# A change to a kernel

A Trainium2 kernel in Tile for eight cores. Each change is traced through the code before it is run; then its result is given, and at the end why.

## The inputs

From the reference program:

~~~python
kernel_name = 'mk_flamingo_gated_d1_seqx_r8_f839dc'
~~~

The reference program's inputs, by name, type and shape, before any split over the cores:

~~~text
x: bfloat16 [128, 64, 128]
ctx_1024: bfloat16 [128, 64, 128]
g_xattn: bfloat16 [1]
g_ffn: bfloat16 [1]
L0_xattn_Wq: bfloat16 [128, 128]
L0_xattn_bq: bfloat16 [128]
L0_xattn_Wk: bfloat16 [128, 128]
L0_xattn_bk: bfloat16 [128]
L0_xattn_Wv: bfloat16 [128, 128]
L0_xattn_bv: bfloat16 [128]
L0_xattn_Wo: bfloat16 [128, 128]
L0_xattn_bo: bfloat16 [128]
L0_ffn_gate_w: bfloat16 [8, 128]
L0_ffn_gate_b: bfloat16 [8]
L0_ffn_w0: bfloat16 [8, 256, 128]
L0_ffn_b0: bfloat16 [8, 256]
L0_ffn_w1: bfloat16 [8, 256, 128]
L0_ffn_b1: bfloat16 [8, 256]
L0_ffn_w2: bfloat16 [8, 128, 256]
L0_ffn_b2: bfloat16 [8, 128]
~~~

## The kernel

This version passes the check below.

~~~python
import numpy as np
import ml_dtypes
from contextlib import ExitStack
from concourse import mybir
F32 = mybir.dt.float32
F32R = mybir.dt.float32r
F16 = mybir.dt.float16
BF = mybir.dt.bfloat16
I32 = mybir.dt.int32
U32 = mybir.dt.uint32
ACT = mybir.ActivationFunctionType
ALU = mybir.AluOpType
AX = mybir.AxisListType
ENG = mybir.EngineType
NPBF = ml_dtypes.bfloat16
SCALE = 8.0 ** -0.5
SHIFT = 9.0
S_MAX = 19.8
N2_MAX = (S_MAX / SCALE) ** 2
def input_shard_spec():
    a = ("core_a", "core_b", "hbm")
    return {"x": (a, None, None), "ctx_1024": (a, None, None)}
def _consts():
    f = np.arange(128)
    d = f % 8
    inv = 1.0 / 10000.0 ** (np.arange(0, 8, 2, dtype=np.float64) / 8)
    th = inv[d % 4]
    sgn = np.where(d < 4, -1.0, 1.0)
    s = np.arange(64)
    cosk = np.cos(th[:, None] * s[None, :])
    sink = sgn[:, None] * np.sin(th[:, None] * s[None, :])
    mask = ((f[:, None] % 32) // 8 == np.arange(4)[None, :]).astype(np.float32)
    iota = np.tile(np.arange(8, dtype=np.float32), (128, 1))
    f32c = np.concatenate([cosk, sink, mask, iota], axis=1).astype(np.float32)
    ident = np.eye(128, dtype=np.float32)
    blk = (f[:, None] // 8 == np.arange(16)[None, :]).astype(np.float32)
    b16c = np.concatenate([ident, blk], axis=1)
    esel = np.zeros((8, 8, 128), np.float32)
    for e in range(8):
        esel[e, e, :] = 1.0
    return f32c, b16c.astype(NPBF), esel.reshape(8, 1024).astype(np.float16)
def kernel(tc, ins, outs):
    nc = tc.nc
    f32c, b16c, eselc = _consts()
    d_f32c = nc.inline_tensor(f32c, name="c_f32")
    d_b16c = nc.inline_tensor(b16c, name="c_b16")
    d_esel = nc.inline_tensor(eselc, name="c_esel")
    out = outs[0]
    with ExitStack() as st:
        cst = st.enter_context(tc.sbuf_pool(name="cst", bufs=1))
        wk0 = st.enter_context(tc.sbuf_pool(name="wk", bufs=2))
        gd0 = st.enter_context(tc.sbuf_pool(name="gd", bufs=2))
        class _Cur:
            pool = wk0
            def tile(self, *a, **k):
                return self.pool.tile(*a, **k)
        wk = _Cur()
        pp = st.enter_context(tc.psum_pool(name="pp", bufs=2))
        st.enter_context(tc.manual_schedule(engines={ENG.PE, ENG.Activation, ENG.DVE, ENG.Pool, ENG.SP}))
        V, A, P_, T_ = nc.vector, nc.scalar, nc.gpsimd, nc.tensor
        def big(name):
            return pp.tile([128, 2, 512], F32, name=name, tag="big", bufs=2)
        def mt(name, shape=(128, 512), dt=F32):
            return pp.tile(list(shape), dt, name=name, tag="m", bufs=4)
        def flat(t):
            return t[:].rearrange("p a b -> p (a b)")
        xd = ins["x"][:].rearrange("b s d -> (b s) d").rearrange("(h p j) d -> h p (j d)", h=2, p=128)
        x_sb = [cst.tile([128, 4, 128], BF, name=f"x{h}") for h in range(2)]
        wn = cst.tile([128, 4, 128], BF, name="wn")
        cb = cst.tile([128, 144], BF, name="cb")
        cf = cst.tile([128, 140], F32, name="cf")
        ctxT = cst.tile([128, 1024], BF, name="ctxT")
        brow = cst.tile([1, 4, 128], BF, name="brow")
        gs = cst.tile([128, 2], BF, name="gs")
        w0T = cst.tile([128, 2048], BF, name="w0T")
        w1T = cst.tile([128, 2048], BF, name="w1T")
        w2T = cst.tile([128, 2, 1024], BF, name="w2T")
        gw = cst.tile([8, 129], BF, name="gw")
        b2 = cst.tile([8, 128], BF, name="b2")
        esel = cst.tile([8, 8, 128], F16, name="esel")
        nc.sync.dma_start(out=flat(x_sb[0]), in_=xd[0])
        A.dma_start(out=cb[:], in_=d_b16c[:])
        nc.sync.dma_start_transpose(out=ctxT[:].unsqueeze(1), in_=ins["ctx_1024"][:].rearrange("b s d -> (b s) d"))
        A.dma_start(out=wn[:, 1], in_=ins["L0_xattn_Wk"][:])
        A.dma_start(out=wn[:, 0], in_=ins["L0_xattn_Wq"][:])
        nc.sync.dma_start(out=cf[:], in_=d_f32c[:])
        for i, n in enumerate(("bq", "bk", "bv", "bo")):
            (P_ if i < 2 else nc.sync).dma_start(out=brow[:, i], in_=ins["L0_xattn_" + n][:].unsqueeze(0))
        P_.dma_start(out=gs[:, 0:1], in_=ins["g_xattn"][:].unsqueeze(0).to_broadcast([128, 1]))
        nc.sync.dma_start(out=flat(x_sb[1]), in_=xd[1])
        nc.sync.dma_start(out=wn[:, 2], in_=ins["L0_xattn_Wv"][:])
        nc.sync.dma_start(out=wn[:, 3], in_=ins["L0_xattn_Wo"][:])
        nc.sync.dma_start_transpose(out=w1T[:].unsqueeze(1), in_=ins["L0_ffn_w1"][:].rearrange("e h d -> (e h) d"))
        nc.sync.dma_start_transpose(out=w0T[:].unsqueeze(1), in_=ins["L0_ffn_w0"][:].rearrange("e h d -> (e h) d"))
        wB = [cst.tile([128, 2048], BF, name=f"wB{i}") for i in range(2)]
        wrow = nc.dram_tensor("wrow", [2, 2048], BF)
        nc.sync.dma_start(out=wrow[1:2, :], in_=w1T[0:1, :])
        nc.sync.dma_start_transpose(out=w2T[:], in_=ins["L0_ffn_w2"][:].rearrange("e d h -> (e d) h"))
        nc.sync.dma_start(out=wrow[0:1, :], in_=w0T[0:1, :])
        nc.sync.dma_start(out=wB[1][:], in_=wrow[1:2, :].to_broadcast([128, 2048]))
        nc.sync.dma_start(out=wB[0][:], in_=wrow[0:1, :].to_broadcast([128, 2048]))
        P_.dma_start(out=gs[:, 1:2], in_=ins["g_ffn"][:].unsqueeze(0).to_broadcast([128, 1]))
        nc.sync.dma_start(out=gw[:, :128], in_=ins["L0_ffn_gate_w"][:])
        nc.sync.dma_start(out=gw[:, 128:129], in_=ins["L0_ffn_gate_b"][:].unsqueeze(1))
        nc.sync.dma_start(out=b2[:], in_=ins["L0_ffn_b2"][:])
        nc.sync.dma_start(out=esel[:].rearrange("p a b -> p (a b)"), in_=d_esel[:])
        cosk, sink = cf[:, 0:64], cf[:, 64:128]
        maskc = cf[:, 128:132]
        iota8 = cf[:, 132:140].unsqueeze(1).to_broadcast([128, 4, 8])
        idb = cb[:, 0:128]
        blk = cb[:, 128:144]
        nhalf = cst.tile([128, 4], F32, name="nhalf")
        P_.memset(nhalf[:], -0.5)
        orow = cst.tile([1, 128], BF, name="orow")
        P_.memset(orow[:], 1.0)
        vbr = [cst.tile([128, 4, 8, 2, 17], F16, name=f"vbr{h}") for h in range(2)]
        zrow = cst.tile([1, 512], BF, name="zrow")
        ones2 = cst.tile([128, 128], F32, name="ones2")
        woq = cst.tile([128, 4, 128], BF, name="woq")
        cq = cst.tile([128, 2, 4, 8, 16], F32, name="cq")
        idh = cst.tile([128, 128], F16, name="idh")
        idf = cst.tile([128, 128], F32, name="idf")
        tg = cst.tile([128, 2], F32, name="tg")
        htg = cst.tile([128, 2], F32, name="htg")
        shift = cst.tile([128, 1], F32, name="shift")
        V.memset(shift[:], -SHIFT)
        warm = cst.tile([128, 1], F32, name="warm")
        A.activation(out=warm[:], in_=shift[:], func=ACT.Tanh)
        def pool_prep0():
            for h in range(2):
                P_.memset(vbr[h][:].rearrange("p a b c d -> p (a b c d)"), 0.0)
                for c in range(2):
                    P_.memset(vbr[h][64 * c:64 * c + 64, :, :, c, 16].rearrange("p a b -> p (a b)"), 1.0)
            P_.memset(ones2[:], 1.0)
        def pool_prep2():
            P_.memset(woq[:].rearrange("p a b -> p (a b)"), 0.0)
            P_.memset(zrow[:], 0.0)
            P_.tensor_copy(out=idf[:], in_=idb)
        def pool_woq():
            for c in range(2):
                for hp in range(2):
                    dst = woq[:, c * 2 + hp].rearrange("p (i c d) -> p i c d", c=2, d=8)[:, :, c]
                    src = wn[:, 3].rearrange("p (i u d) -> p i u d", u=2, d=8)[:, :, hp]
                    P_.tensor_copy(out=dst, in_=src)
        wT = cst.tile([128, 4, 128], BF, name="wT")
        wrT = cst.tile([128, 2, 128], BF, name="wrT")
        woz = cst.tile([128, 4, 128], BF, name="woz")
        bias = cst.tile([128, 4], F32, name="bias")
        bob = cst.tile([128, 128], F32, name="bob")
        xb = [cst.tile([128, 4, 128], F32, name=f"xb{h}") for h in range(2)]
        bvc = cst.tile([128, 1], BF, name="bvc")
        gT = cst.tile([128, 8], F32, name="gT")
        ghl = cst.tile([128, 16], F16, name="ghl")
        w0p = cst.tile([128, 2048], F16, name="w0p")
        w1p = cst.tile([128, 2048], F16, name="w1p")
        def swap(dst, src, pre):
            s_ = src.rearrange(f"p {pre}(h t r) -> p {pre}h t r", t=2, r=4)
            d_ = dst.rearrange(f"p {pre}(h t r) -> p {pre}h t r", t=2, r=4)
            return [(d_[..., 0, :], s_[..., 1, :]), (d_[..., 1, :], s_[..., 0, :])]
        def wprep():
            wps = mt("wps", (128, 4, 128), BF)
            for i in range(2):
                T_.transpose(wps[:, i], wn[:, i], idb)
            A.activation(out=wT[:, 0:2], in_=wps[:, 0:2], func=ACT.Copy)
            for t in range(2):
                s_ = wps[:, 0:2].rearrange("p a (h t r) -> p (a h) t r", t=2, r=4)
                d_ = wrT[:].rearrange("p a (h t r) -> p (a h) t r", t=2, r=4)
                V.tensor_copy(out=d_[:, :, t], in_=s_[:, :, 1 - t])
        def bprep():
            br = cst.tile([1, 2, 128], BF, name="br")
            for t in range(2):
                s_ = brow[:, 0:2].rearrange("p a (h t r) -> p (a h) t r", t=2, r=4)
                d_ = br[:].rearrange("p a (h t r) -> p (a h) t r", t=2, r=4)
                V.tensor_copy(out=d_[:, :, t], in_=s_[:, :, 1 - t])
            H[0]["br"] = br
        def bprep2():
            br = H[0]["br"]
            bps = mt("bps", (128, 5))
            for i in range(2):
                T_.matmul(bps[:, i:i + 1], lhsT=brow[:, i], rhs=orow[:, 0:1], start=True, stop=True)
                T_.matmul(bps[:, 2 + i:3 + i], lhsT=br[:, i], rhs=orow[:, 0:1], start=True, stop=True)
            T_.matmul(bps[:, 4:5], lhsT=brow[:, 2], rhs=orow[:, 0:1], start=True, stop=True)
            V.tensor_copy(out=bias[:], in_=bps[:, 0:4])
            V.tensor_copy(out=bvc[:], in_=bps[:, 4:5])
        def wvprep():
            wps = mt("wpsv", (128, 128), BF)
            T_.transpose(wps[:], wn[:, 2], idb)
            A.activation(out=wT[:, 2], in_=wps[:], func=ACT.Copy)
        def woprep():
            wps = mt("wpso", (128, 5, 128), BF)
            for i in range(4):
                T_.transpose(wps[:, i], woq[:, i], idb)
            T_.transpose(wps[:, 4], wn[:, 3], idb)
            A.activation(out=flat(woz), in_=wps[:, 0:4].rearrange("p a b -> p (a b)"), func=ACT.Copy)
            A.activation(out=wT[:, 3], in_=wps[:, 4], func=ACT.Copy)
            bop = mt("bop", (128, 128))
            T_.matmul(bop[:], lhsT=orow[:], rhs=brow[:, 3], start=True, stop=False)
            T_.matmul(bop[:], lhsT=bvc[:].to_broadcast([128, 128]), rhs=wT[:, 3], start=False, stop=True)
            A.activation(out=bob[:], in_=bop[:], func=ACT.Copy, scale=tg[:, 0:1])
        def xbias(h):
                P_.tensor_tensor(out=xb[h][:], in0=x_sb[h][:], in1=bob[:].unsqueeze(1).to_broadcast([128, 4, 128]), op=ALU.add)
        def gprep():
            gf = cst.tile([8, 128], F32, name="gf")
            gwl = cst.tile([8, 1], F32, name="gwl")
            V.tensor_copy(out=gwl[:], in_=gw[:, 0:1])
            V.tensor_scalar(out=gf[:, 1:128], in0=gw[:, 1:128], scalar1=gwl[:], scalar2=None, op0=ALU.subtract)
            V.tensor_copy(out=gf[:, 0:1], in_=gw[:, 128:129])
            gps = mt("gps", (128, 8))
            T_.transpose(gps[:], gf[:], idf[0:8, 0:8])
            V.tensor_copy(out=gT[:], in_=gps[:])
            V.tensor_copy(out=ghl[:, 0:8], in_=gT[:])
            V.tensor_tensor(out=ghl[:, 8:16], in0=gT[:], in1=ghl[:, 0:8], op=ALU.subtract)
            A.activation(out=tg[:, 1:2], in_=gs[:, 1:2], func=ACT.Tanh)
            V.tensor_scalar(out=htg[:, 0:1], in0=tg[:, 1:2], scalar1=0.5, scalar2=None, op0=ALU.mult)
            V.tensor_scalar(out=htg[:, 1:2], in0=tg[:, 1:2], scalar1=-0.5, scalar2=None, op0=ALU.mult)
        def fold(i):
            src_, dst_ = (w0T, w1T)[i], (w0p, w1p)[i]
            for k in range(2):
                sl = slice(1024 * k, 1024 * k + 1024)
                P_.tensor_tensor(out=dst_[:, sl], in0=src_[:, sl], in1=wB[i][:, sl], op=ALU.subtract)
        def fold_b(i):
            P_.dma_start(out=(w0p, w1p)[i][0:1, :], in_=ins[("L0_ffn_b0", "L0_ffn_b1")[i]][:].rearrange("e h -> (e h)").unsqueeze(0))
        def ln_stats(src, name):
            stt = wk.tile([128, 4, 6], F32, name="stt" + name)
            mv = wk.tile([128, 4, 2], F32, name="mv" + name)
            for j in range(4):
                V.bn_stats(out=stt[:, j], in_=src[:, j])
            for j in range(4):
                V.bn_aggr(out=mv[:, j], in_=stt[:, j])
            ve = wk.tile([128, 4], F32, name="ve" + name)
            rs = wk.tile([128, 4], F32, name="rs" + name)
            V.tensor_scalar(out=ve[:], in0=mv[:, :, 1], scalar1=1e-5, scalar2=None, op0=ALU.add)
            P_.tensor_tensor(out=rs[:], in0=ve[:], in1=nhalf[:], op=ALU.pow)
            return mv, rs
        def ln_apply(st_, src, dst, engs):
            mv, rs = st_
            nm = wk.tile([128, 4], F32, name="nm")
            V.scalar_tensor_tensor(out=nm[:], in0=mv[:, :, 0], scalar=-1.0, in1=rs[:], op0=ALU.mult, op1=ALU.mult)
            for j in range(4):
                e_ = engs[j]
                if e_ is A:
                    A.activation(out=dst[:, j], in_=src[:, j], func=ACT.Identity, scale=rs[:, j:j + 1], bias=nm[:, j:j + 1])
                else:
                    e_.tensor_scalar(out=dst[:, j], in0=src[:, j], scalar1=rs[:, j:j + 1], scalar2=nm[:, j:j + 1], op0=ALU.mult, op1=ALU.add)
        H = [dict(), dict()]
        def ln_a(h):
            H[h]["lna"] = ln_stats(x_sb[h], "a")
        def ln_a2(h, engs):
            H[h]["xn"] = wk.tile([128, 4, 128], F16, name="xn")
            ln_apply(H[h]["lna"], x_sb[h], H[h]["xn"], engs)
        def xt_a(h):
            xps = mt("xps", (128, 4, 128), F16)
            for j in range(4):
                T_.transpose(xps[:, j], H[h]["xn"][:, j], idh[:])
            H[h]["xnT"] = wk.tile([128, 512], F16, name="xnT")
            A.activation(out=H[h]["xnT"][:], in_=flat(xps), func=ACT.Copy)
        def proj(h, i):
            rhs = H[h]["xnT"][:] if i == 0 else ctxT[:, 512 * h:512 * h + 512]
            pa, pb = mt("pa"), mt("pb")
            T_.matmul(pa[:], lhsT=wT[:, i], rhs=rhs, start=True, stop=True)
            T_.matmul(pb[:], lhsT=wrT[:, i], rhs=rhs, start=True, stop=True)
            H[h]["pab", i] = (pa, pb)
            if i == 0:
                sq = wk.tile([128, 512], BF, name="sqq")
                A.activation(out=sq[:], in_=pa[:], func=ACT.Square, bias=bias[:, 0:1])
                H[h]["sqq"] = sq
        def rope(h, i):
            pa, pb = H[h]["pab", i]
            t1 = wk.tile([128, 512], F16, name="t1")
            t2 = wk.tile([128, 512], F16, name="t2")
            if i == 0:
                v = lambda a: a
                ct, sn = [cq[:, t].rearrange("p j b u -> p (j b u)") for t in range(2)]
            else:
                v = lambda a: a.rearrange("p (b s) -> p b s", s=64)
                ct, sn = [t.unsqueeze(1).to_broadcast([128, 8, 64]) for t in (cosk, sink)]
            V.scalar_tensor_tensor(out=v(t1[:]), in0=v(pa[:]), scalar=bias[:, i:i + 1], in1=ct, op0=ALU.add, op1=ALU.mult)
            V.scalar_tensor_tensor(out=v(t2[:]), in0=v(pb[:]), scalar=bias[:, 2 + i:3 + i], in1=sn, op0=ALU.add, op1=ALU.mult)
            r = wk.tile([128, 512], F16, name="rqk"[0:1] + "qk"[i])
            V.tensor_tensor(out=r[:], in0=t1[:], in1=t2[:], op=ALU.add)
            if i == 1:
                km = wk.tile([128, 8], F32, name="km")
                kh = wk.tile([128, 8], F16, name="kh")
                V.tensor_reduce(out=km[:], in_=v(r[:]), axis=AX.X, op=ALU.add)
                P_.tensor_scalar(out=kh[:], in0=km[:], scalar1=1.0 / 64, scalar2=0.0, op0=ALU.mult, op1=ALU.add)
                rc = wk.tile([128, 512], F16, name="rc")
                P_.tensor_tensor(out=v(rc[:]), in0=v(r[:]), in1=kh[:].unsqueeze(2).to_broadcast([128, 8, 64]), op=ALU.subtract)
                r = rc
            H[h]["qk"[i]] = r
        def masks(h):
            q = H[h]["q"]
            qbd = wk.tile([128, 4, 512], F16, name="qbd")
            for j in range(4):
                if j == 3:
                    A.activation(out=qbd[:, j], in_=q[:], func=ACT.Copy, scale=maskc[:, j:j + 1])
                else:
                    V.tensor_scalar(out=qbd[:, j], in0=q[:], scalar1=maskc[:, j:j + 1], scalar2=None, op0=ALU.mult)
            H[h]["qbd"] = qbd
        def kguard(h):
            sq = wk.tile([128, 512], BF, name="sqk")
            A.activation(out=sq[:], in_=H[h]["k"][:], func=ACT.Square)
            nk = mt("nk", (16, 512))
            T_.matmul(nk[:], lhsT=blk, rhs=sq[:], start=True, stop=True)
            H[h]["nk"] = wk.tile([16, 8], F32, name="nkm")
            V.tensor_reduce(out=H[h]["nk"][:], in_=nk[:].rearrange("p (b s) -> p b s", s=64), axis=AX.X, op=ALU.max)
        def masks(h):
            q = H[h]["q"]
            qbd = wk.tile([128, 4, 512], F16, name="qbd")
            for j in range(4):
                if h == 1:
                    P_.tensor_scalar(out=qbd[:, j], in0=q[:], scalar1=maskc[:, j:j + 1], scalar2=0.0, op0=ALU.mult, op1=ALU.add)
                elif j == 3:
                    A.activation(out=qbd[:, j], in_=q[:], func=ACT.Copy, scale=maskc[:, j:j + 1])
                else:
                    V.tensor_scalar(out=qbd[:, j], in0=q[:], scalar1=maskc[:, j:j + 1], scalar2=None, op0=ALU.mult)
            H[h]["qbd"] = qbd
        flag = cst.tile([128, 1], I32, name="flag")
        safe = [cst.tile([128, 1], F32, name=f"safe{h}") for h in range(2)]
        cnt0 = cst.tile([128, 1], F32, name="cnt0")
        def qguard(h):
            nq = mt("nq", (16, 512))
            T_.matmul(nq[:], lhsT=blk, rhs=H[h]["sqq"][:], start=True, stop=True)
            nqm = wk.tile([16, 8], F32, name="nqm")
            V.tensor_reduce(out=nqm[:], in_=nq[:].rearrange("p (j b u) -> p b j u", j=4, b=8), axis=AX.XY, op=ALU.max)
            H[h]["nq"] = nqm
        def guard(h):
            nqm = H[h]["nq"]
            pr = wk.tile([16, 8], F32, name="pr")
            V.tensor_tensor(out=pr[:], in0=nqm[:], in1=H[h]["nk"][:], op=ALU.mult)
            pm = wk.tile([16, 1], F32, name="pm")
            V.tensor_reduce(out=pm[:], in_=pr[:], axis=AX.X, op=ALU.max)
            bd = wk.tile([16, 1], F32, name="bd")
            V.tensor_scalar(out=bd[:], in0=pm[:], scalar1=N2_MAX, scalar2=None, op0=ALU.is_gt)
            cps = mt("cps", (128, 1))
            T_.matmul(cps[:], lhsT=ones2[0:16, :], rhs=bd[:], start=True, stop=True)
            V.tensor_scalar(out=safe[h][:], in0=cps[:], scalar1=0.5, scalar2=SCALE, op0=ALU.is_lt, op1=ALU.mult)
            if h == 0:
                V.tensor_copy(out=cnt0[:], in_=cps[:])
            else:
                V.tensor_scalar(out=flag[:], in0=cps[:], scalar1=cnt0[:], scalar2=None, op0=ALU.add)
        def vproj(h):
            cT = ctxT[:, 512 * h:512 * h + 512]
            vps = mt("vps", (128, 4, 128))
            for p in range(4):
                for c in range(2):
                    T_.matmul(vps[64 * c:64 * c + 64, p], lhsT=cT[:, 256 * c + 64 * p:256 * c + 64 * p + 64], rhs=wT[:, 2],
                              start=True, stop=True)
            for c in range(2):
                s_ = slice(64 * c, 64 * c + 64)
                A.activation(out=vbr[h][s_, :, :, c, 0:16].rearrange("p a b d -> p (a b) d"),
                             in_=vps[s_].rearrange("p a (b d) -> p (a b) d", d=16), func=ACT.Copy, scale=tg[s_, 0:1])
        def qk_mm(h, u, rr, more=None):
            S = big("S")
            for r in range(2):
                for pi in range(2):
                    for c in range(2):
                        b = 4 * c + 2 * u + pi
                        R = slice(64 * rr + 32 * r, 64 * rr + 32 * r + 32)
                        rhs = H[h]["qbd"][R].rearrange("p s (j b u) -> p s j b u", j=4, b=8)[:, :, :, b]
                        o_ = S[64 * c:64 * c + 64, r, 256 * pi:256 * pi + 256].rearrange("p (s j u) -> p s j u", s=4, j=4)
                        T_.matmul(o_, lhsT=H[h]["k"][R, 64 * b:64 * b + 64], rhs=rhs, start=True, stop=more is None,
                                  skip_group_check=more is not None, tile_position=(64 * rr + 32 * r, 64 * c))
                    if more is not None:
                        more(S, r, pi)
            return S
        def expo(S, scale, bias_):
            P = wk.tile([128, 2, 2, 4, 64], F16, name="P", bufs=3)
            A.activation(out=P[:].rearrange("p r a s q -> p (r a s q)"), in_=flat(S), func=ACT.Exp, scale=scale, bias=bias_)
            return P
        def av(h, u, rr, P, os_):
            for pi in range(2):
                for r in range(2):
                    for sl in range(2):
                        i = 4 * rr + 2 * r + sl
                        T_.matmul(os_[pi][:, i], lhsT=P[:, r, pi, 2 * sl:2 * sl + 2].rearrange("p h q -> p (h q)"),
                                  rhs=vbr[h][:, 2 * u + pi, i].rearrange("p c d -> p (c d)"), start=True, stop=True)
        def norm(o):
            ov = o[:].rearrange("p i (c d) -> p (i c) d", c=2)
            rl = wk.tile([128, 16], F32, name="rl")
            V.reciprocal(out=rl[:], in_=ov[:, :, 16])
            a = wk.tile([128, 16, 8], F16, name="Ah", bufs=3)
            for hp in range(2):
                s_ = slice(64 * hp, 64 * hp + 64)
                V.tensor_tensor(out=a[s_], in0=ov[s_, :, 8 * hp:8 * hp + 8], in1=rl[s_].unsqueeze(2).to_broadcast([64, 16, 8]), op=ALU.mult)
            return a
        def tr(h, u, as_):
            tp = mt("tp", (128, 2, 128), F16)
            for pi in range(2):
                T_.transpose(tp[:, pi], as_[pi][:].rearrange("p a d -> p (a d)"), idh[:])
            A.activation(out=H[h]["T"][:, :, 2 * u:2 * u + 2], in_=tp[:].rearrange("p b (a u) -> p a b u", u=16), func=ACT.Copy)
        def x1_(h):
            xp = mt("xp", (128, 4, 128))
            for j in range(4):
                for hp in range(2):
                    for c in range(2):
                        T_.matmul(xp[64 * c:64 * c + 64, j], lhsT=H[h]["T"][:, hp * 4 + j].rearrange("p b u -> p (b u)"),
                                  rhs=woz[:, c * 2 + hp], start=(hp == 0), stop=(hp == 1), skip_group_check=True)
            V.tensor_tensor(out=flat(H[h]["x1"]), in0=flat(xp), in1=flat(xb[h]), op=ALU.add)
        def guarded(h):
            q, k = H[h]["q"], H[h]["k"]
            qs = wk.tile([128, 8, 4, 16], F16, name="t1")
            V.tensor_copy(out=qs[:], in_=q[:].rearrange("p (j b u) -> p b j u", j=4, b=8))
            kbd = wk.tile([128, 4, 512], F16, name="kbd", bufs=1)
            for j in range(4):
                V.tensor_scalar(out=kbd[:, j], in0=k[:], scalar1=maskc[:, j:j + 1], scalar2=None, op0=ALU.mult)
            cbo = wk.tile([128, 128], F32, name="cbo", bufs=1)
            V.memset(cbo[:], 0.0)
            for c in range(2):
                V.memset(cbo[64 * c:64 * c + 64, 64 * c:64 * c + 64], 1.0)
            idr = wk.tile([128, 64], F32, name="idr", bufs=1)
            V.tensor_tensor(out=idr[:], in0=idf[:, 0:64], in1=idf[:, 64:128], op=ALU.add)
            for u in range(2):
                os_ = [mt("og", (128, 8, 34)) for _ in range(2)]
                for rr in range(2):
                    M = big("M")
                    for r in range(2):
                        for pi in range(2):
                            for c in range(2):
                                b = 4 * c + 2 * u + pi
                                R = slice(64 * rr + 32 * r, 64 * rr + 32 * r + 32)
                                T_.matmul(M[64 * c:64 * c + 64, r, 256 * pi:256 * pi + 256].rearrange("p (s k) -> p s k", s=4),
                                          lhsT=qs[R, b].rearrange("p j u -> p (j u)"), rhs=kbd[R, :, 64 * b:64 * b + 64],
                                          start=True, stop=True, tile_position=(64 * rr + 32 * r, 64 * c))
                    mx = wk.tile([128, 16], F32, name="gmx")
                    V.tensor_reduce(out=mx[:], in_=M[:].rearrange("p r (a k) -> p (r a) k", k=64), axis=AX.X, op=ALU.max)
                    nx = wk.tile([128, 16], F32, name="gnx")
                    V.tensor_scalar(out=nx[:], in0=mx[:], scalar1=-1.0, scalar2=None, op0=ALU.mult)
                    R_ = wk.tile([128, 16, 64], F32, name="gR", bufs=1)
                    V.tensor_tensor(out=R_[:], in0=idr[:].unsqueeze(1).to_broadcast([128, 16, 64]),
                                    in1=nx[:].unsqueeze(2).to_broadcast([128, 16, 64]), op=ALU.mult)
                    def more(S, r, pi):
                        a = (r * 2 + pi) * 4
                        T_.matmul(S[:, r, 256 * pi:256 * pi + 256], lhsT=cbo[:], rhs=R_[:, a:a + 4].rearrange("p a q -> p (a q)"),
                                  start=False, stop=True, skip_group_check=True)
                    P = expo(qk_mm(h, u, rr, more), SCALE, 0.0)
                    av(h, u, rr, P, os_)
                tr(h, u, [norm(o) for o in os_])
        def ln_b1(h):
            H[h]["lnb"] = ln_stats(H[h]["x1"], "b")
        def ln_b2(h, engs):
            xn2 = wk.tile([128, 4, 128], F32, name="xn2")
            ln_apply(H[h]["lnb"], H[h]["x1"], xn2, engs)
            P_.memset(xn2[:, :, 0:1], 1.0)
            H[h]["xn2"] = xn2
        def xt_b(h):
            xps2 = mt("xps2", (128, 4, 128))
            for j in range(4):
                T_.transpose(xps2[:, j], H[h]["xn2"][:, j], idf[:])
            A.activation(out=H[h]["xT"][:], in_=flat(xps2), func=ACT.Copy)
            xlo = wk.tile([128, 512], F16, name="xlo")
            V.tensor_tensor(out=xlo[:], in0=flat(xps2), in1=H[h]["xT"][:], op=ALU.subtract)
            H[h]["xlo"] = xlo
        def gate(h):
            lgp = mt("lgp", (128, 4, 8))
            for j in range(4):
                hi, lo = H[h]["xT"][:, 128 * j:128 * j + 128], H[h]["xlo"][:, 128 * j:128 * j + 128]
                T_.matmul(lgp[:, j], lhsT=hi, rhs=ghl[:, 0:8], start=True, stop=False)
                T_.matmul(lgp[:, j], lhsT=hi, rhs=ghl[:, 8:16], start=False, stop=False)
                T_.matmul(lgp[:, j], lhsT=lo, rhs=ghl[:, 0:8], start=False, stop=True)
            lg = wk.tile([128, 4, 8], F32, name="lg")
            V.tensor_copy(out=lg[:], in_=lgp[:])
            mx = wk.tile([128, 4, 8], F32, name="mx")
            mi = wk.tile([128, 4, 8], U32, name="mi")
            for j in range(4):
                V.max(out=mx[:, j], in_=lg[:, j])
            dv = wk.tile([128, 4], F32, name="dv")
            V.tensor_tensor(out=dv[:], in0=mx[:, :, 0], in1=mx[:, :, 1], op=ALU.subtract)
            th = wk.tile([128, 4], F32, name="th")
            A.activation(out=th[:], in_=dv[:], func=ACT.Tanh, scale=0.5)
            for j in range(4):
                V.max_index(out=mi[:, j], in_max=mx[:, j], in_values=lg[:, j])
            mf = wk.tile([128, 4, 2], F32, name="mf")
            V.tensor_copy(out=mf[:], in_=mi[:, :, 0:2])
            ww = wk.tile([128, 2, 4], F32, name="ww")
            e_ = [wk.tile([128, 4, 8], F32, name=f"eq{r}") for r in range(2)]
            for r in range(2):
                V.tensor_tensor(out=e_[r][:], in0=iota8, in1=mf[:, :, r:r + 1].to_broadcast([128, 4, 8]), op=ALU.is_equal)
            for r in range(2):
                V.tensor_scalar(out=ww[:, r], in0=th[:], scalar1=htg[:, r:r + 1], scalar2=htg[:, 0:1], op0=ALU.mult, op1=ALU.add)
                V.tensor_tensor(out=e_[r][:], in0=e_[r][:], in1=ww[:, r].unsqueeze(2).to_broadcast([128, 4, 8]), op=ALU.mult)
            wt = wk.tile([128, 4, 8], F32, name="wt")
            V.tensor_tensor(out=wt[:], in0=e_[0][:], in1=e_[1][:], op=ALU.add)
            H[h]["wt"] = wt
        def wtr(h):
            wtp = mt("wtp", (8, 4, 128))
            for j in range(4):
                T_.transpose(wtp[:, j], H[h]["wt"][:, j], idf[:])
            V.tensor_copy(out=H[h]["wTt"][:], in_=wtp[:])
        wd = nc.dram_tensor("wd", [2, 8, 512], F16)
        wbb = [cst.tile([128, 8, 512], F16, name=f"wbb{h}") for h in range(2)]
        def wbc(h):
            nc.sync.dma_start(out=wd[h], in_=flat(H[h]["wTt"]))
            nc.sync.dma_start(out=wbb[h][:].rearrange("p e n -> p (e n)"),
                              in_=wd[h].rearrange("e n -> (e n)").unsqueeze(0).to_broadcast([128, 4096]))
        def xw_(h, e, mode):
            if mode == 0:
                wb = mt("wb")
                T_.matmul(wb[:], lhsT=esel[:, e], rhs=flat(H[h]["wTt"]), start=True, stop=True)
                V.tensor_tensor(out=H[h]["xw"][:, e], in0=H[h]["xT"][:], in1=wb[:], op=ALU.mult)
            else:
                (V if mode == 1 else P_).tensor_tensor(out=H[h]["xw"][:, e], in0=H[h]["xT"][:], in1=wbb[h][:, e], op=ALU.mult)
        def y0(h):
            y = pp.tile([128, 4, 128], F32, name="y", tag="m", bufs=4)
            T_.matmul(flat(y), lhsT=zrow[:, 0:128], rhs=zrow[:], start=True, stop=False, skip_group_check=True)
            for j in range(4):
                T_.matmul(y[:, j], lhsT=H[h]["wTt"][:, j], rhs=b2[:], start=False, stop=False, skip_group_check=True)
            H[h]["y"] = y
        def h1_(h, e):
            h1 = big("h1")
            for kk in range(2):
                T_.matmul(h1[:, kk], lhsT=w1p[:, e * 256 + kk * 128:e * 256 + kk * 128 + 128], rhs=H[h]["xT"][:], start=True, stop=True)
            s = wk.tile([128, 2, 512], BF, name="s", bufs=3)
            A.activation(out=flat(s), in_=flat(h1), func=ACT.Silu)
            H[h]["s", e] = s
        def h0_(h, e):
            a = wk.tile([128, 2, 512], BF, name="a", bufs=3)
            for kk in range(2):
                h0 = mt("h0")
                T_.matmul(h0[:], lhsT=w0p[:, e * 256 + kk * 128:e * 256 + kk * 128 + 128], rhs=H[h]["xw"][:, e], start=True, stop=True)
                V.tensor_tensor(out=a[:, kk], in0=h0[:], in1=H[h]["s", e][:, kk], op=ALU.mult)
            H[h]["a", e] = a
        def y_(h, e):
            y, a = H[h]["y"], H[h]["a", e]
            for kk in range(2):
                for j in range(4):
                    T_.matmul(y[:, j], lhsT=a[:, kk, 128 * j:128 * j + 128], rhs=w2T[:, kk, 128 * e:128 * e + 128],
                              start=False, stop=(e == 7 and kk == 1), skip_group_check=True)
        od = out[:].rearrange("b s d -> (b s) d").rearrange("(r h p j) d -> h p r (j d)", r=8, h=2, p=128)
        def send(h):
            yo = wk.tile([128, 512], BF, name="yo")
            V.tensor_tensor(out=yo[:], in0=flat(H[h]["y"]), in1=flat(H[h]["x1"]), op=ALU.add)
            every = cst.tile([128, 8, 512], BF, name=f"every{h}")
            with tc.collective(replica_groups=[list(range(8))], shared_outs=[every[:]], sems=1) as cc:
                (recv,) = cc.sems
                inc = cc.remote_dma_broadcast_einops(every[:], yo[:], remote_sem=recv, repeat="R p f -> S p R f")
                cc.wait_inc(recv, inc, acquire=[every[:]])
            nc.sync.dma_start(out=od[h], in_=every[:])
        def load_flag():
            H[0]["bad"] = nc.values_load(flag[0:1, 0:1], min_val=0, max_val=32)
        def maybe_guarded():
            with tc.If(H[0]["bad"] > 0):
                wk.pool = gd0
                guarded(0)
                x1_(0)
                ln_b1(0)
                ln_b2(0, (V, V, P_, P_))
                xt_b(0)
                gate(0)
                wtr(0)
                guarded(1)
                wk.pool = wk0
        V.tensor_copy(out=idh[:], in_=idb)
        Su, Os = {}, {}
        units = [(h, u, rr) for h in range(2) for u in range(2) for rr in range(2)]
        for h in range(2):
            H[h]["T"] = cst.tile([128, 8, 4, 16], F16, name=f"T{h}")
            H[h]["x1"] = cst.tile([128, 4, 128], F32, name=f"x1_{h}")
            H[h]["xT"] = cst.tile([128, 512], F16, name=f"xT{h}")
            H[h]["wTt"] = cst.tile([8, 4, 128], F16, name=f"wTt{h}")
            H[h]["xw"] = cst.tile([128, 8, 512], F16, name=f"xw{h}")
        def step_qk(n):
            h, u, rr = units[n]
            Su[n] = expo(qk_mm(h, u, rr), safe[h][:], shift[:])
        def step_av(n):
            h, u, rr = units[n]
            if rr == 0:
                Os[h, u] = [mt("o", (128, 8, 34)) for _ in range(2)]
            av(h, u, rr, Su[n], Os[h, u])
        def step_post(n):
            h, u, rr = units[n]
            Os[h, u] = [norm(o) for o in Os[h, u]]
        ln_a(0)
        wprep()
        bprep()
        ln_a(1)
        ln_a2(0, (V, A, V, A))
        proj(0, 1)
        bprep2()
        xt_a(0)
        pool_prep0()
        rope(0, 1)
        proj(0, 0)
        for t, src in enumerate((cosk, sink)):
            P_.tensor_copy(out=cq[:, t], in_=src.rearrange("p (u j) -> p j u", j=4).unsqueeze(2).to_broadcast([128, 4, 8, 16]))
        ln_a2(1, (P_, A, P_, A))
        rope(0, 0)
        kguard(0)
        qguard(0)
        masks(0)
        guard(0)
        proj(1, 1)
        step_qk(0)
        A.activation(out=tg[:, 0:1], in_=gs[:, 0:1], func=ACT.Tanh)
        wvprep()
        xt_a(1)
        rope(1, 1)
        vproj(0)
        step_qk(1)
        pool_prep2()
        pool_woq()
        proj(1, 0)
        step_av(0)
        rope(1, 0)
        step_qk(2)
        step_av(1)
        kguard(1)
        qguard(1)
        step_post(1)
        masks(1)
        step_qk(3)
        vproj(1)
        guard(1)
        fold(1)
        tr(0, 0, Os[0, 0])
        step_av(2)
        step_qk(4)
        fold_b(1)
        woprep()
        step_av(3)
        step_qk(5)
        step_post(3)
        xbias(0)
        step_av(4)
        step_qk(6)
        tr(0, 1, Os[0, 1])
        gprep()
        xbias(1)
        step_av(5)
        x1_(0)
        step_qk(7)
        ln_b1(0)
        step_post(5)
        step_av(6)
        ln_b2(0, (V, P_, V, P_))
        load_flag()
        fold(0)
        tr(1, 0, Os[1, 0])
        step_av(7)
        xt_b(0)
        step_post(7)
        gate(0)
        tr(1, 1, Os[1, 1])
        wtr(0)
        maybe_guarded()
        wbc(0)
        x1_(1)
        h1_(0, 0)
        fold_b(0)
        for e in range(3):
            xw_(0, e, 0)
        y0(0)
        ln_b1(1)
        for h in range(2):
            for e in range(8):
                if e < 7:
                    h1_(h, e + 1)
                elif h == 0:
                    h1_(1, 0)
                h0_(h, e)
                if h == 0 and e < 5:
                    xw_(0, e + 3, 1 + e % 2)
                if e > 0:
                    y_(h, e - 1)
                if h == 0 and e == 0:
                    ln_b2(1, (P_, P_, P_, P_))
                if h == 0 and e == 1:
                    xt_b(1)
                if h == 0 and e == 2:
                    gate(1)
                if h == 0 and e == 3:
                    wtr(1)
                    wbc(1)
                if h == 0 and e == 6:
                    xw_(1, 0, 1)
                    xw_(1, 1, 2)
                if h == 1 and e < 6:
                    xw_(1, e + 2, 1 + e % 2)
            if h == 0:
                y0(1)
            y_(h, 7)
            send(h)
~~~

## The check

Each version is built for the chip and then run in the instruction-level simulator with its race detector on. The run must end, and the outputs must be finite and agree with the reference within bounds. A version can fail by a data race, a semaphore race, a deadlock, NaN or inf, wrong values, a read of memory that it has not written, or a refusal by the build. The simulator fills memory that was never written with NaN and refuses most reads of bytes that still belong to an earlier tile. Tile gives a tile its slot at its first write; tiles of one tag take their slots in the order in which the code first writes them, while other ready work may be reordered; a deadlock over slots is found when the kernel is built.

## Change 1, to the kernel above

~~~diff
--- before.py
+++ after.py
@@ -84,12 +84,14 @@
         A.dma_start(out=wn[:, 1], in_=ins["L0_xattn_Wk"][:])
         A.dma_start(out=wn[:, 0], in_=ins["L0_xattn_Wq"][:])
         nc.sync.dma_start(out=cf[:], in_=d_f32c[:])
-        for i, n in enumerate(("bq", "bk", "bv", "bo")):
-            (P_ if i < 2 else nc.sync).dma_start(out=brow[:, i], in_=ins["L0_xattn_" + n][:].unsqueeze(0))
-        P_.dma_start(out=gs[:, 0:1], in_=ins["g_xattn"][:].unsqueeze(0).to_broadcast([128, 1]))
+        for i, n in enumerate(("bq", "bk")):
+            A.dma_start(out=brow[:, i], in_=ins["L0_xattn_" + n][:].unsqueeze(0))
         nc.sync.dma_start(out=flat(x_sb[1]), in_=xd[1])
         nc.sync.dma_start(out=wn[:, 2], in_=ins["L0_xattn_Wv"][:])
         nc.sync.dma_start(out=wn[:, 3], in_=ins["L0_xattn_Wo"][:])
+        for i, n in ((2, "bv"), (3, "bo")):
+            P_.dma_start(out=brow[:, i], in_=ins["L0_xattn_" + n][:].unsqueeze(0))
+        P_.dma_start(out=gs[:, 0:1], in_=ins["g_xattn"][:].unsqueeze(0).to_broadcast([128, 1]))
         nc.sync.dma_start_transpose(out=w1T[:].unsqueeze(1), in_=ins["L0_ffn_w1"][:].rearrange("e h d -> (e h) d"))
         nc.sync.dma_start_transpose(out=w0T[:].unsqueeze(1), in_=ins["L0_ffn_w0"][:].rearrange("e h d -> (e h) d"))
         wB = [cst.tile([128, 2048], BF, name=f"wB{i}") for i in range(2)]
@@ -127,11 +129,11 @@
         warm = cst.tile([128, 1], F32, name="warm")
         A.activation(out=warm[:], in_=shift[:], func=ACT.Tanh)
         def pool_prep0():
+            P_.memset(ones2[:], 1.0)
             for h in range(2):
                 P_.memset(vbr[h][:].rearrange("p a b c d -> p (a b c d)"), 0.0)
                 for c in range(2):
                     P_.memset(vbr[h][64 * c:64 * c + 64, :, :, c, 16].rearrange("p a b -> p (a b)"), 1.0)
-            P_.memset(ones2[:], 1.0)
         def pool_prep2():
             P_.memset(woq[:].rearrange("p a b -> p (a b)"), 0.0)
             P_.memset(zrow[:], 0.0)
@@ -175,13 +177,11 @@
             H[0]["br"] = br
         def bprep2():
             br = H[0]["br"]
-            bps = mt("bps", (128, 5))
+            bps = mt("bps", (128, 4))
             for i in range(2):
                 T_.matmul(bps[:, i:i + 1], lhsT=brow[:, i], rhs=orow[:, 0:1], start=True, stop=True)
                 T_.matmul(bps[:, 2 + i:3 + i], lhsT=br[:, i], rhs=orow[:, 0:1], start=True, stop=True)
-            T_.matmul(bps[:, 4:5], lhsT=brow[:, 2], rhs=orow[:, 0:1], start=True, stop=True)
             V.tensor_copy(out=bias[:], in_=bps[:, 0:4])
-            V.tensor_copy(out=bvc[:], in_=bps[:, 4:5])
         def wvprep():
             wps = mt("wpsv", (128, 128), BF)
             T_.transpose(wps[:], wn[:, 2], idb)
@@ -193,6 +193,9 @@
             T_.transpose(wps[:, 4], wn[:, 3], idb)
             A.activation(out=flat(woz), in_=wps[:, 0:4].rearrange("p a b -> p (a b)"), func=ACT.Copy)
             A.activation(out=wT[:, 3], in_=wps[:, 4], func=ACT.Copy)
+            bvp = mt("bvp", (128, 1))
+            T_.matmul(bvp[:], lhsT=brow[:, 2], rhs=orow[:, 0:1], start=True, stop=True)
+            A.activation(out=bvc[:], in_=bvp[:], func=ACT.Copy)
             bop = mt("bop", (128, 128))
             T_.matmul(bop[:], lhsT=orow[:], rhs=brow[:, 3], start=True, stop=False)
             T_.matmul(bop[:], lhsT=bvc[:].to_broadcast([128, 128]), rhs=wT[:, 3], start=False, stop=True)
@@ -296,9 +299,11 @@
                 else:
                     V.tensor_scalar(out=qbd[:, j], in0=q[:], scalar1=maskc[:, j:j + 1], scalar2=None, op0=ALU.mult)
             H[h]["qbd"] = qbd
+        def kguard_sq(h):
+            H[h]["sqk"] = wk.tile([128, 512], BF, name="sqk")
+            A.activation(out=H[h]["sqk"][:], in_=H[h]["k"][:], func=ACT.Square)
         def kguard(h):
-            sq = wk.tile([128, 512], BF, name="sqk")
-            A.activation(out=sq[:], in_=H[h]["k"][:], func=ACT.Square)
+            sq = H[h]["sqk"]
             nk = mt("nk", (16, 512))
             T_.matmul(nk[:], lhsT=blk, rhs=sq[:], start=True, stop=True)
             H[h]["nk"] = wk.tile([16, 8], F32, name="nkm")
@@ -478,13 +483,11 @@
             for r in range(2):
                 V.tensor_scalar(out=ww[:, r], in0=th[:], scalar1=htg[:, r:r + 1], scalar2=htg[:, 0:1], op0=ALU.mult, op1=ALU.add)
                 V.tensor_tensor(out=e_[r][:], in0=e_[r][:], in1=ww[:, r].unsqueeze(2).to_broadcast([128, 4, 8]), op=ALU.mult)
-            wt = wk.tile([128, 4, 8], F32, name="wt")
-            V.tensor_tensor(out=wt[:], in0=e_[0][:], in1=e_[1][:], op=ALU.add)
-            H[h]["wt"] = wt
+            V.tensor_tensor(out=H[h]["wt"][:], in0=e_[0][:], in1=e_[1][:], op=ALU.add)
         def wtr(h):
-            wtp = mt("wtp", (8, 4, 128))
-            for j in range(4):
-                T_.transpose(wtp[:, j], H[h]["wt"][:, j], idf[:])
+            wtp = mt("wtp", (8, 4, 128), F16)
+            for j in range(4):
+                T_.transpose(wtp[:, j], H[h]["wt"][:, j], idh[:])
             V.tensor_copy(out=H[h]["wTt"][:], in_=wtp[:])
         wd = nc.dram_tensor("wd", [2, 8, 512], F16)
         wbb = [cst.tile([128, 8, 512], F16, name=f"wbb{h}") for h in range(2)]
@@ -546,7 +549,6 @@
                 ln_b2(0, (V, V, P_, P_))
                 xt_b(0)
                 gate(0)
-                wtr(0)
                 guarded(1)
                 wk.pool = wk0
         V.tensor_copy(out=idh[:], in_=idb)
@@ -557,10 +559,17 @@
             H[h]["x1"] = cst.tile([128, 4, 128], F32, name=f"x1_{h}")
             H[h]["xT"] = cst.tile([128, 512], F16, name=f"xT{h}")
             H[h]["wTt"] = cst.tile([8, 4, 128], F16, name=f"wTt{h}")
+            H[h]["wt"] = cst.tile([128, 4, 8], F16, name=f"wt{h}")
             H[h]["xw"] = cst.tile([128, 8, 512], F16, name=f"xw{h}")
         def step_qk(n):
             h, u, rr = units[n]
             Su[n] = expo(qk_mm(h, u, rr), safe[h][:], shift[:])
+        def step_qk_mm(n):
+            h, u, rr = units[n]
+            Su[n] = qk_mm(h, u, rr)
+        def step_exp(n):
+            h, u, rr = units[n]
+            Su[n] = expo(Su[n], safe[h][:], shift[:])
         def step_av(n):
             h, u, rr = units[n]
             if rr == 0:
@@ -569,82 +578,88 @@
         def step_post(n):
             h, u, rr = units[n]
             Os[h, u] = [norm(o) for o in Os[h, u]]
+        pool_prep0()
         ln_a(0)
         wprep()
         bprep()
-        ln_a(1)
+        bprep2()
+        proj(0, 1)
         ln_a2(0, (V, A, V, A))
-        proj(0, 1)
-        bprep2()
+        for t, src in enumerate((cosk, sink)):
+            A.activation(out=cq[:, t], in_=src.rearrange("p (u j) -> p j u", j=4).unsqueeze(2).to_broadcast([128, 4, 8, 16]), func=ACT.Copy)
         xt_a(0)
-        pool_prep0()
         rope(0, 1)
         proj(0, 0)
-        for t, src in enumerate((cosk, sink)):
-            P_.tensor_copy(out=cq[:, t], in_=src.rearrange("p (u j) -> p j u", j=4).unsqueeze(2).to_broadcast([128, 4, 8, 16]))
-        ln_a2(1, (P_, A, P_, A))
+        proj(1, 1)
+        kguard_sq(0)
         rope(0, 0)
-        kguard(0)
         qguard(0)
         masks(0)
+        kguard(0)
+        step_qk_mm(0)
+        step_qk_mm(1)
+        ln_a(1)
         guard(0)
-        proj(1, 1)
-        step_qk(0)
+        step_exp(0)
+        step_exp(1)
+        ln_a2(1, (P_, A, P_, A))
         A.activation(out=tg[:, 0:1], in_=gs[:, 0:1], func=ACT.Tanh)
         wvprep()
+        vproj(0)
+        rope(1, 1)
         xt_a(1)
-        rope(1, 1)
-        vproj(0)
-        step_qk(1)
+        step_qk(2)
+        step_av(0)
+        proj(1, 0)
+        step_qk(3)
+        step_av(1)
+        kguard_sq(1)
+        rope(1, 0)
+        step_post(1)
+        masks(1)
+        qguard(1)
+        kguard(1)
+        step_qk_mm(4)
+        step_av(2)
+        step_qk_mm(5)
+        tr(0, 0, Os[0, 0])
+        step_av(3)
         pool_prep2()
         pool_woq()
-        proj(1, 0)
-        step_av(0)
-        rope(1, 0)
-        step_qk(2)
-        step_av(1)
-        kguard(1)
-        qguard(1)
-        step_post(1)
-        masks(1)
-        step_qk(3)
+        guard(1)
+        step_exp(4)
         vproj(1)
-        guard(1)
-        fold(1)
-        tr(0, 0, Os[0, 0])
-        step_av(2)
-        step_qk(4)
-        fold_b(1)
+        step_post(3)
+        step_exp(5)
         woprep()
-        step_av(3)
-        step_qk(5)
-        step_post(3)
         xbias(0)
         step_av(4)
         step_qk(6)
         tr(0, 1, Os[0, 1])
         gprep()
-        xbias(1)
         step_av(5)
+        step_qk(7)
         x1_(0)
-        step_qk(7)
         ln_b1(0)
         step_post(5)
         step_av(6)
         ln_b2(0, (V, P_, V, P_))
         load_flag()
-        fold(0)
         tr(1, 0, Os[1, 0])
         step_av(7)
         xt_b(0)
         step_post(7)
+        xbias(1)
+        tr(1, 1, Os[1, 1])
         gate(0)
-        tr(1, 1, Os[1, 1])
+        maybe_guarded()
+        x1_(1)
+        fold(1)
+        fold_b(1)
         wtr(0)
-        maybe_guarded()
+        h1_(0, 0)
         wbc(0)
-        x1_(1)
-        h1_(0, 0)
+        fold(0)
         fold_b(0)
         for e in range(3):
             xw_(0, e, 0)
~~~

### Trace

1. Hunks in order:
- Loads: `bq`/`bk` move to the `A` queue. `bv`/`bo` and `gs[:, 0:1]` go on `P_` after the `Wo` load. Same `brow` and `gs` bytes.
- `pool_prep0`: the `ones2` memset comes first.
- `bprep2`: `bps` shrinks to 4 columns and the `bvc` write leaves.
- `woprep`: new `bvp` (tag "m", `(128, 1)`), with an `A` copy into `bvc`.
- `kguard` is split, with the Square in `kguard_sq`.
- `gate`/`wtr`: `wt` becomes a `cst` F16 tile, and `wtp` becomes F16 with identity `idh`.
- `maybe_guarded` loses `wtr(0)`.
- New `wt{h}` tiles, `step_qk_mm` and `step_exp`.
- Main order: reshuffled; `cq` is made by `A`; folds and `wtr(0)` follow the `If`.

2. Loads. Who fills `brow` before each read? `bprep` and `bprep2` read `brow[:, 0:2]`, filled on the `A` queue. `bvp` reads `brow[:, 2]` and `bop` reads `brow[:, 3]`, both filled on `P_`. All four writes precede their readers in code, so Tile places the DMA waits. The DMAs neither cast nor transpose, so either queue is legal by the Trainium skill's DMA page.

3. `bvc`. Its old writer is gone. Does a read come first? Its only reader is `lhsT=bvc[:].to_broadcast([128, 128])` in `woprep`, after `A.activation(out=bvc[:], in_=bvp[:], func=ACT.Copy)`. The matmul into `bvp` is a complete start/stop group in its own bank, and `orow` was memset at setup. Closed. `bias` still reads exactly the four columns that `bps` gets.

4. `cq` on `A`. The input is `[128, 4, 8, 16]` with steps 1, 0, 4; the output is contiguous F32 in SBUF. That is three free dims, as in the `tr` activation. Copy at default scale gives the same cos/sin values. It is written before `rope(0, 0)`, its first reader; `rope(0, 1)` uses `cosk`/`sink` directly.

5. Tag "m", four slots, first stretch: `wps`, `bps`, `pa`/`pb` of `proj(0, 1)`.
- `xps` needs `wps` back, freed by the `wT` and `wrT` copies already queued.
- `proj(0, 0)` takes the slot of `bps` (freed by the `bias` copy) and one freed by `rope(0, 1)`.
- `proj(1, 1)` takes the other rope slot and the slot of `xps`.

Now four projection tiles are live. Does `nq` wait on something behind it? `rope(0, 0)` on `V` precedes `qguard(0)` and frees two, and the `sqq` Square on `A` is earlier too. `nq` and `nk` take those. `cps` reuses `nq` after its reduce; `wpsv` and `vps` take the slots of `nk` and `cps`. `xps` of `xt_a(1)` takes whichever frees first: `wpsv`, by its `A` copy, or the pair of `rope(1, 1)`, which depends on earlier work such as matmuls and Pool work. No cycle.

6. Middle stretch. `step_av(0)` makes two `o` tiles and `proj(1, 0)` two more: four live. `rope(1, 0)` frees two and `step_post(1)` two, both on `V` ahead of the `qguard(1)` reduce. Then come `nq`, `nk`, two `o` from `step_av(2)`, `tp` in the slot of `nq`, `cps` in the slot of `nk`, and `vps` in that of `tp` or `cps`. `step_post(3)` precedes `woprep`, so `wpso`, `bvp` and `bop` find freed slots; their readers on `A` are in the same order. After them: two `o`, `tp`, `gps`; `xp` after the `tp` copy; the next two `o` after the `gps` and `xp` readers or `step_post(5)`. Each release is queued before or independently of its taker.

7. Tag "big", two slots. `step_qk_mm(0)` and `(1)` take both. PE then issues `guard(0)`'s `cps`, not another S, so `safe[0]` arrives and both exps run. S2 and S3 follow. `step_qk_mm(4)` and `(5)` need `step_qk(2)` and `(3)`'s exps, which stand earlier on `A` and use `safe[0]`. `A` then reaches `step_exp(4)`, waiting for `safe[1]`. That comes from `V` after `cps`; PE reaches it past `tr(0, 0)` and `step_av(3)`. Does either need `A` beyond `step_exp(4)`? `tr` writes a fresh `tp`, whose copy is before `step_exp(4)`, and `step_av(3)` needs P3, already written. No cycle.

8. Tag "P", three slots. P3 needs `step_av(0)`, P4 `step_av(1)`, P5 `step_av(2)`, P6 `step_av(3)`, P7 `step_av(4)`. All stand earlier on PE. "Ah", three slots: the second tile of `step_post(3)` needs `tr(0, 0)`, issued first; `step_post(5)` needs `tr(0, 1)`, `step_post(7)` needs `tr(1, 0)`. Both precede.

9. `Su`. `step_qk_mm(n)` stores S and `step_exp(n)` replaces it with P. For n = 0, 1, 4, 5 the exp precedes `step_av(n)`. `vproj(0)` precedes `step_av(0)`, `vproj(1)` precedes `step_av(4)`, and `pool_prep0` writes the zeros and ones of `vbr` first. `sqk` is stored by `kguard_sq(h)` after `rope(h, 1)` and read by `kguard(h)`.

10. `wt` in F16. Does precision change? `wTt` was already F16, so the rounding only moves ahead of an exact transpose. `wtp` is F16, matching its input as the Trainium skill's PSUM page asks of transposes; 128-element runs start at multiples of 256 bytes, so pairs align. `idh` is copied at the start. The `V` read of F16 PSUM is legal.

11. The `If`. With `wtr(0)` gone from it, does a taken branch leave stale weights? `gate(0)` inside writes the same persistent `H[0]["wt"]`, and `wtr(0)` now runs after the `If`, so either path feeds it. The branch's other temporaries come from `gd0`. `xb[1]` is written before the `If` and read by `x1_(1)` after it.

12. Late Pool work. `fold(1)` and `fold_b(1)` precede `h1_(0, 0)`; `fold(0)` and `fold_b(0)` precede `h0_`. The row-0 DMA follows its fold under the tracked overlap. `pool_prep2` writes `woq`, `zrow` and `idf` before `woprep`, `y0` and `gprep` read them. SBUF change is small: the F32 `wt` tag leaves two pools and two 64-byte tiles come in.

13. Weighing. The riskiest new access is two score tiles held in "big" while the guard count is still pending, twice. It closes because `guard(h)` uses tag "m" only and its inputs precede the pending exp. The next riskiest is `wt` across the `If`, closed by the `cst` tile. No fault is found; a pass is expected, with the residual risk in a slot cycle not counted here.

Verdict before the run: it passes the check (chance of passing: 87 in 100).

### Result

The version passed the check.

## Why change 1 passed

A near version produced NaN or inf:

~~~text
concourse.bass_interp.WorkerFailure: Worker process crashed during simulation: 1 (exit code 1), 2 (exit code 1), 3 (exit code 1), 4 (exit code 1), 5 (exit code 1), 6 (exit code 1), 7 (exit code 1), 8 (exit code 1)
Worker 1 raised bass_rust.NonfiniteError: wtp_1272 has 4096 nan elements, 100%
(The other workers' errors are in this exception's `raised`, and on stderr.)
~~~

From that version to this one:

~~~diff
--- before.py
+++ after.py
@@ -484,7 +484,5 @@
                 V.tensor_scalar(out=ww[:, r], in0=th[:], scalar1=htg[:, r:r + 1], scalar2=htg[:, 0:1], op0=ALU.mult, op1=ALU.add)
                 V.tensor_tensor(out=e_[r][:], in0=e_[r][:], in1=ww[:, r].unsqueeze(2).to_broadcast([128, 4, 8]), op=ALU.mult)
-            wt = wk.tile([128, 4, 8], F16, name="wt")
-            V.tensor_tensor(out=wt[:], in0=e_[0][:], in1=e_[1][:], op=ALU.add)
-            H[h]["wt"] = wt
+            V.tensor_tensor(out=H[h]["wt"][:], in0=e_[0][:], in1=e_[1][:], op=ALU.add)
         def wtr(h):
             wtp = mt("wtp", (8, 4, 128), F16)
@@ -562,4 +560,5 @@
             H[h]["xT"] = cst.tile([128, 512], F16, name=f"xT{h}")
             H[h]["wTt"] = cst.tile([8, 4, 128], F16, name=f"wTt{h}")
+            H[h]["wt"] = cst.tile([128, 4, 8], F16, name=f"wt{h}")
             H[h]["xw"] = cst.tile([128, 8, 512], F16, name=f"xw{h}")
         def step_qk(n):
~~~

The easiest place to break was `wt` across the `If`. The change drops `wtr(0)` from `maybe_guarded` and calls it once, after the branch, while `gate(0)` runs both before the `If` and inside it. The reader after the join needs one buffer that both calls fill. `H[h]["wt"] = cst.tile([128, 4, 8], F16, name=f"wt{h}")` makes it before the branch, and `V.tensor_tensor(out=H[h]["wt"][:], ...)` writes those same bytes each time.

The near version made `wt` by `wk.tile` inside `gate`. While the program is traced, the call inside the `If` rebinds `H[0]["wt"]` to a second tile, from `gd0`, whose only writer is in the arm. The transposes after the join then read that tile. With the arm not taken it was never written and holds NaN, hence `wtp_1272 has 4096 nan elements, 100%`: 8·4·128 = 4096, the whole transposed tile. That the arm was skipped is inferred from the message; the taken arm is not run.

In the kernel before the change `wtr(0)` also stood in the arm, after its `gate(0)`, and wrote the persistent `wTt`, so a rebound `wt` was read only there. The rule comes from the code (Python rebinding under a runtime branch) and the checker's NaN fill.

On a chip. No chip run of this version is shown, and a pass in the simulator leaves that open.

The trace in hindsight. The forecast was right. Step 11 decided it: it asked what both paths feed to `wtr(0)` and closed on the persistent `H[0]["wt"]`. It framed the danger as stale weights on a taken branch; the near run shows the skipped branch as the one that fails with a tile made per call, and step 13's "closed by the `cst` tile" still names the right line. Recomputed counts: two "big" slots, four "m", three "P", three "Ah", 64 bytes per `wt` tile (4·8·2), all agree. The pass settles the slot-cycle doubt left in step 13 for this build. One sentence of step 11 is too wide: only the branch's SBUF temporaries come from `gd0`, while its PSUM tiles (`og`, `M`, `S`, `tp`, `xp`, `xps2`, `lgp`) come from `pp`; the verdict does not turn on it.

To carry over. When a consumer is moved out of a runtime `If` to after the join, check that the tile it reads was made before the branch and is written on the path that skips the arm; a tile made again inside the arm rebinds the name to bytes the other path never writes.
